# Attention pairs: softmax denominators summed on GpSimd for all key tiles, the first block copied by ScalarE, the last two key tiles' heads merged into one PSUM bank, and the step schedules reordered

A Trainium2 kernel in raw Bass, reviewed for correctness before it was run.

## The reference

~~~python
import numpy as np
import jax
import jax.numpy as jnp
def _softmax(x, axis=-1):
    return jax.nn.softmax(x, axis=axis)
def _gelu(x):
    return jax.nn.gelu(x, approximate=True)
def _silu(x):
    return jax.nn.silu(x)
def _sigmoid(x):
    return jax.nn.sigmoid(x)
def _layernorm(x, axis=-1, eps=1e-05):
    m = jnp.mean(x, axis=axis, keepdims=True)
    v = jnp.var(x, axis=axis, keepdims=True)
    return (x - m) / jnp.sqrt(v + eps)
def _scatter_add(tgt, idx, src, axis=0):
    return tgt.at[idx].add(src)
def _segment_sum(src, seg, n):
    return jax.ops.segment_sum(src, seg, n)
kernel_name = 'mk_prb_d1_jaxref_r2_d10c29'
def setup_inputs(seed: int=0):
    np.random.seed(seed)
    _w = jnp.asarray
    def _L0_attn_setup():
        import jax, jax.numpy as jnp
        import numpy as np
        B, S, D, H = (4, 1024, 512, 16)
        HD = D // H
        key = jax.random.key(seed)
        ks = jax.random.split(key, 5)
        s = 1.0 / np.sqrt(D)
        return {'x': jax.random.normal(ks[0], (B, S, D), dtype=jnp.float32), 'W_attn': jax.random.normal(ks[1], (D, 3 * D), dtype=jnp.float32) * s, 'b_attn': jnp.zeros((3 * D,), dtype=jnp.float32), 'W_proj': jax.random.normal(ks[2], (D, D), dtype=jnp.float32) * s, 'b_proj': jnp.zeros((D,), dtype=jnp.float32)}
    _L0_attn_in = _L0_attn_setup()
    def _L0_ffn_setup():
        import jax, jax.numpy as jnp
        import numpy as np
        BLOCK = 16
        _GRID = jnp.array([0.0, 0.5, 1.0, 1.5, 2.0, 3.0, 4.0, 6.0], dtype=jnp.float32)
        _MID = jnp.array([0.25, 0.75, 1.25, 1.75, 2.5, 3.5, 5.0], dtype=jnp.float32)
        def fp4_quant_dequant(x):
            shape = x.shape
            xb = x.reshape(shape[:-1] + (shape[-1] // BLOCK, BLOCK))
            scale = jnp.max(jnp.abs(xb), axis=-1, keepdims=True) / 6.0
            scale = jnp.maximum(scale, jnp.float32(1e-12))
            xn = xb / scale
            idx = jnp.searchsorted(_MID, jnp.abs(xn))
            q = _GRID[idx] * jnp.sign(xn) * scale
            return q.reshape(shape)
        def fp4_linear(x, w):
            xq = fp4_quant_dequant(x)
            wq = fp4_quant_dequant(w)
            return jnp.einsum('bsk,nk->bsn', xq, wq)
        key = jax.random.key(seed)
        k1, k2, k3, k4 = jax.random.split(key, 4)
        H, I = (512, 1408)
        x = jax.random.normal(k1, (4, 2048, H), dtype=jnp.float32)
        w_gate = jax.random.normal(k2, (I, H), dtype=jnp.float32) * 0.02
        w_up = jax.random.normal(k3, (I, H), dtype=jnp.float32) * 0.02
        w_down = jax.random.normal(k4, (H, I), dtype=jnp.float32) * 0.02
        return {'x': x, 'w_gate': w_gate, 'w_up': w_up, 'w_down': w_down}
    _L0_ffn_in = _L0_ffn_setup()
    _d = {'L0_attn_x': _L0_attn_in['x'], 'L0_attn_W_attn': _L0_attn_in['W_attn'], 'L0_attn_b_attn': _L0_attn_in['b_attn'], 'L0_attn_W_proj': _L0_attn_in['W_proj'], 'L0_attn_b_proj': _L0_attn_in['b_proj'], 'L0_ffn_w_gate': _L0_ffn_in['w_gate'], 'L0_ffn_w_up': _L0_ffn_in['w_up'], 'L0_ffn_w_down': _L0_ffn_in['w_down']}
    _x0 = _d['L0_attn_x']
    _d['L0_attn_x'] = jax.random.normal(jax.random.fold_in(jax.random.key(seed), 1), (8, 1024, 512), dtype=_x0.dtype)
    del _x0
    return _d
def reference(L0_attn_x, L0_attn_W_attn, L0_attn_b_attn, L0_attn_W_proj, L0_attn_b_proj, L0_ffn_w_gate, L0_ffn_w_up, L0_ffn_w_down):
    def _L0_attn_ref(x, W_attn, b_attn, W_proj, b_proj):
        import jax, jax.numpy as jnp
        import numpy as np
        B, S, D, H = (4, 1024, 512, 16)
        HD = D // H
        Bx, Sx, Dx = x.shape
        qkv = x @ W_attn + b_attn
        q, k, v = jnp.split(qkv, 3, axis=-1)
        q = q.reshape(Bx, Sx, H, HD).transpose(0, 2, 1, 3)
        k = k.reshape(Bx, Sx, H, HD).transpose(0, 2, 1, 3)
        v = v.reshape(Bx, Sx, H, HD).transpose(0, 2, 1, 3)
        att = jnp.einsum('bhqd,bhkd->bhqk', q, k) * HD ** (-0.5)
        causal = jnp.tril(jnp.ones((Sx, Sx), dtype=bool))
        att = jnp.where(causal[None, None], att, -jnp.inf)
        att = jax.nn.softmax(att, axis=-1)
        y = jnp.einsum('bhqk,bhkd->bhqd', att, v)
        y = y.transpose(0, 2, 1, 3).reshape(Bx, Sx, Dx)
        return y @ W_proj + b_proj
    def _L0_ffn_ref(x, w_gate, w_up, w_down):
        import jax, jax.numpy as jnp
        import numpy as np
        BLOCK = 16
        _GRID = jnp.array([0.0, 0.5, 1.0, 1.5, 2.0, 3.0, 4.0, 6.0], dtype=jnp.float32)
        _MID = jnp.array([0.25, 0.75, 1.25, 1.75, 2.5, 3.5, 5.0], dtype=jnp.float32)
        def fp4_quant_dequant(x):
            shape = x.shape
            xb = x.reshape(shape[:-1] + (shape[-1] // BLOCK, BLOCK))
            scale = jnp.max(jnp.abs(xb), axis=-1, keepdims=True) / 6.0
            scale = jnp.maximum(scale, jnp.float32(1e-12))
            xn = xb / scale
            idx = jnp.searchsorted(_MID, jnp.abs(xn))
            q = _GRID[idx] * jnp.sign(xn) * scale
            return q.reshape(shape)
        def fp4_linear(x, w):
            xq = fp4_quant_dequant(x)
            wq = fp4_quant_dequant(w)
            return jnp.einsum('bsk,nk->bsn', xq, wq)
        gate = fp4_linear(x, w_gate)
        y = fp4_linear(x, w_up)
        h = jax.nn.silu(gate) * y
        return fp4_linear(h, w_down)
    x = L0_attn_x
    xn = _layernorm(x, axis=-1)
    x = x + _L0_attn_ref(xn, L0_attn_W_attn, L0_attn_b_attn, L0_attn_W_proj, L0_attn_b_proj) + _L0_ffn_ref(xn, L0_ffn_w_gate, L0_ffn_w_up, L0_ffn_w_down)
    return x
_drawn_inputs = setup_inputs
def setup_inputs(seed=0):
    import zlib
    import numpy as np
    out = dict(_drawn_inputs(seed))
    spreads = {'L0_attn_b_attn': (0.0, 0.1), 'L0_attn_b_proj': (0.0, 0.1)}
    factors = {}
    for name, (base, spread) in spreads.items():
        noise = np.random.default_rng([zlib.crc32(name.encode()), seed]).standard_normal(out[name].shape)
        drawn = base * np.exp(spread * noise) if base else spread * noise
        out[name] = jnp.asarray(drawn.astype(out[name].dtype))
    for name, factor in factors.items():
        out[name] = (out[name] * factor).astype(out[name].dtype)
    return out
~~~

## The kernel before

This version passed the check below.

Parts that the change does not touch are left out, as marked.

~~~python
from contextlib import ExitStack
import concourse.bass as bass
from concourse import mybir
P = 128
ALU = mybir.AluOpType
ACT = mybir.ActivationFunctionType
AX = mybir.AxisListType
F32 = mybir.dt.float32
F32R = mybir.dt.float32r
BF16 = mybir.dt.bfloat16
HEADS = 16
EPS = 1e-5
MASKED = -1e30
BLK = 16
ROUND = float(2 ** 22)
TIE = 1.0 - 2.0 ** -24
MIN_SCALE = 1e-12
class Memory:
    def __init__(self, nc):
        self.nc, self.top, self.start = nc, -(-nc.sbuf_base // 32) * 32, {}
    def after(self, name, shape, dt=F32):
        self.start[name] = self.top
# ... lines 23 to 31 left out
def attention(nc, ctx, banks, memory, shared, x, w_attn, b_attn, w_proj, b_proj, w_gate, w_up, w_down, qk_scratch, ones_scratch,
              inv_scratch, acc, wq):
    B, S, D = x.shape
    HD = D // HEADS
    KC = D // P
    ST = S // P
    HG = P // HD
    G = HEADS // HG
    PAIRS = HEADS // 2
    HP = 2 * HD
    QC = 512
    NQ = S // QC
    PER = QC // P
    NQK = 2 * G * NQ
    SCALE = float(HD) ** -0.5
    KS = 3 * HD
    KM = KS + 2
    PARTS = [[(h, max(c * QC, kt * P), (c + 1) * QC - max(c * QC, kt * P))
              for c in reversed(range(NQ)) if (c + 1) * QC > kt * P for h in range(2)] for kt in range(ST)]
    NPARTS = sum(len(parts) for parts in PARTS)
    PART0 = [sum(len(parts) for parts in PARTS[:kt]) for kt in range(ST + 1)]
    ST_RING, SLOTS, XR = 3, 4, 4
    RINGED = 5
    PT0 = {}
    for kt in range(RINGED - 1):
        PT0[kt] = 2 * P * sum(ST - k for k in range(kt))
    PT0[RINGED - 1] = PT0[1]
    PT_COLS = 2 * P * sum(ST - k for k in range(RINGED - 1))
    TAIL0 = {kt: 2 * P * sum(ST - k for k in range(RINGED, kt)) for kt in range(RINGED, ST)}
    TAIL = 2 * P * sum(ST - k for k in range(RINGED, ST))
    def summed(p):
        return RINGED if p < PAIRS - 1 else 3
    SUM_ORDER = [1, 0, 2, 3, 4]
    FREED = {0: 2, 1: 1, 2: 3, 3: 4, 4: 5}
    SUMS = sum(summed(p) for p in range(PAIRS))
    TILES = 2 * ST
    TILE = [(h, q) for h in range(2) for t in range(ST // 2) for q in (ST // 2 + t, ST // 2 - 1 - t)]
    STEPS = ["T T MT P3 P5 T MT S0 S1 T S2 S3 M2 MT M3 P6 DEN P7",
             "S0 S1 S2 T MT T MT M2 T S3 MT M3",
             "S0 S1 T S2 T MT M2 P0 S3 T T MT M3 P1",
             "S0 T T MT S1 S2 S3 M2 P2",
             "S0 M3- M0 MAX T S1 MT M1",
             "S0 T S1 M0 MT M1",
             "S0 T MT M0 P4 S1",
             "S0 S1 M1- M0 M1"]
    VECTOR_STEPS = "R R R Y0 R Y1 DEN R R R R R R R INV R R MAX R R R"
    FLAT = " ".join(STEPS).split()
    EARLY = TILES - FLAT[:FLAT.index("MAX")].count("T")
    AHEAD_OF_ALL = EARLY + FLAT[:FLAT.index("S0")].count("T")
    AFTER_DEN = EARLY + FLAT[:FLAT.index("DEN")].count("T")
    PV_HERE = [int(step[1:]) for u in range(ST) for step in STEPS[u].split() if step[0] == "P" and int(step[1:]) < u]
    PV_LATER = [int(step[1:]) for u in range(ST) for step in STEPS[u].split() if step[0] == "P" and int(step[1:]) >= u]
    PV_AT = {kt: i for i, kt in enumerate(PV_HERE + PV_LATER)}
    def tile_of(n):
        return divmod(TILES + EARLY + n, TILES)
    assert FLAT.count("T") == TILES and sorted(PV_AT) == list(range(ST))
    assert PV_HERE[0] == 0 and (PV_HERE + PV_LATER)[-2:] == [ST - 2, ST - 1]
    AHEAD = 2 * NQ
    QK = [(g, r, c) for c in range(NQ) for g in range(AHEAD // 2) for r in range(2)]
    QK += [(g, r, c) for g in range(AHEAD // 2, G) for r in range(2) for c in range(NQ)]
    GROUP0 = max(i for i, (g, _, _) in enumerate(QK) if g == 0) + 1
    OUT = [*range(ST // 2, ST), *range(ST // 2)]
    PROJ = """QK0 QK1 QK2 T4 QK3 T5 V0 T6 V1 T7 V2 QK4 QK5 V3 V4 V5 QK6 QK7
              QK8 QK9 QK10 QK11 QK12 QK13 QK14 QK15 V6 V7""".split()
    PROJ = [(use.rstrip("0123456789"), int(use.lstrip("TQKV"))) for use in PROJ]
    DENSE = [use for use in PROJ if use[0] != "T"] + [("P", k) for k in range(ST)]
    DN = {use: i for i, use in enumerate(DENSE)}
    ND = len(DENSE)
    assert NQ == 2 and XR == PER and AHEAD == ST - XR and len(QK) == NQK and len(PROJ) == NQK + ST + ST - XR
    assert ND % 2 == 0 and (PAIRS * NPARTS) % ST_RING == 0
    F = w_gate.shape[0]
    FC = F // P
    UNITS = 3 * FC
    PER_BATCH = 4
    GATE, UP, DOWN = range(3)
    LEFT = [(UP, FC - 1), *((DOWN, u) for u in range(B - 1, FC))]
    REST = [(0, FC - B + 1, GATE, B - 1), (FC - B + 1, B - 1, UP, B - 1)]
    assert UNITS == B * PER_BATCH + 1 and D == KC * P and PER_BATCH == 4 and len(LEFT) == PER_BATCH + 1
    NB = D // BLK
    sb = memory.after
    def sem(name):
        return ctx.enter_context(nc.semaphore(name))
# ... lines 114 to 140 left out
    ps_s = banks.enter_context(nc.psum_tensor("ps_s", [P, S], F32))
    ps_st = banks.enter_context(nc.psum_tensor("ps_st", [P, ST_RING, 512], F32))
    ps_y = banks.enter_context(nc.psum_tensor("ps_y", [P, QC], F32))
    ps_dense = banks.enter_context(nc.psum_tensor("ps_dense", [P, 2, 512], F32))
# ... lines 145 to 168 left out
    m_hi, m_lo = sem("a_m_hi"), sem("a_m_lo")
    m_in = sem("a_m_in")
    st_full = sem("a_st_full")
    st_exp = sem("a_st_exp")
    pv_done = sem("a_pv_done")
    den_in = sem("a_den_in")
    inverted = sem("a_inverted")
    inv_out = sem("a_inv_out")
    bias_cols, bias_full, bias_sum = sem("a_bias_cols"), sem("a_bias_full"), sem("a_bias_sum")
    summed_up = sem("a_summed_up")
    den_full = sem("a_den_full")
    den_copy = sem("a_den_copy")
    inv_in = sem("a_inv_in")
    last_inverted = sem("a_last_inverted")
    y_div = sem("a_y_div")
    res_in = [sem(f"a_res_in{i}") for i in range(2)]
    o_res = sem("a_o_res")
    o_sum = sem("a_o_sum")
    o_out = [sem(f"a_o_out{i}") for i in range(2)]
    q_in = [sem(f"a_q_in{i}") for i in range(2)]
    q_chain = sem("a_q_chain")
    q_t, q_abs, q_d, q_q = sem("a_q_t"), sem("a_q_abs"), sem("a_q_d"), sem("a_q_q")
    q_full, q_hi, q_lo = sem("a_q_full"), sem("a_q_hi"), sem("a_q_lo")
    q_out = [sem(f"a_q_out{i}") for i in range(2)]
    wgu_in = sem("a_wgu_in")
    wd_in = sem("a_wd_in")
    ONE = 1
    LOOPED = [*x_in, bn_part, bn_tile, var_eps, rstd, normed, kept, d_full, t_full, t_hi, t_lo, qk_hi, qk_lo, *qk_out,
              v_done, *stack_in, s_full, s_max, m_full, m_hi, m_lo, m_in, st_full, st_exp, pv_done, summed_up, den_full,
              den_copy, den_in, inverted, last_inverted, inv_out, inv_in, y_div, *res_in, o_res, o_sum, *o_out,
              *q_in, q_chain, q_t, q_abs, q_d, q_q, q_full, q_hi, q_lo, *q_out]
    DMA = 16
    LOADS = 7
    LOADS_AFTER = {GROUP0 - 1: LOADS, 6: 1, 7: 1, 8: 1, 9: 1, 10: 2, 11: 1}
    def w_stage(k):
        return pt[:, k * 3 * D:(k + 1) * 3 * D]
    def stack(p):
        s = p % SLOTS
        return stack01[:, s] if s < 2 else arena[:, s - 2]
    def bank(kind, i):
        return ps_dense[:, DN[kind, i] % 2]
    ob, res = rob[:, 0:2], rob[:, 2:4]
    dn = ob[:, 0]
    tail = rob[:, 1:4].rearrange("p a n -> p (a n)")
    def v_head(t, p, h):
        first = (2 * p + h) * HD
        return v[:, t, first:first + HD]
    def sums(h):
        return stage[:, h].rearrange("p a n -> p (a n)")
    def by_tile(a):
        return a.rearrange("p (t n) -> p t n", n=P)
    def exps(kt):
        cols = (ST - kt) * P
        a = pt[:, PT0[kt]:PT0[kt] + 2 * cols] if kt < RINGED else tail[:, TAIL0[kt]:TAIL0[kt] + 2 * cols]
        return a.rearrange("p (h n) -> p h n", h=2)
    def parity_tiles(kt, s):
        return kt + (s - kt) % 2
    def exps_of_parity(kt, h, s):
        return by_tile(exps(kt)[:, h])[:, parity_tiles(kt, s) - kt::2]
    def y_rows(h, s):
        first = (h + 2 * s) * HD
        return slice(first, first + HD)
    def y_cols(kt, s):
        return slice(parity_tiles(kt, s) // 2 * P, QC)
    def scores_bank(p, n):
# ... lines 234 to 238 left out
    def y_bank(p):
        return ps_dense[:, 1] if p % 2 == 0 else ps_y[:, :]
    def den_bank(p):
        return ps_dense[:, 0] if p < PAIRS - 1 else ps_s[:, 0:QC]
    NDEN = PAIRS - 1
    unit_space = [pt[:, i * 5 * D:(i + 1) * 5 * D].rearrange("p (a n) -> p a n", a=5) for i in range(2)]
    unit_scales = [pt[:, 10 * D + i * 3 * NB:10 * D + (i + 1) * 3 * NB].rearrange("p (a n) -> p a n", a=3) for i in range(2)]
    LINKS = 5
# ... lines 247 to 259 left out
    DOWN_READY = FC - 2
    PIECE_AT = [2, 1, 1, 1, 1, 0, 0, 0]
    def beside_projection(final):
        return (3, 4) if final else (2, 3)
    def filled(eng, b, kind, i):
        eng.wait_ge(d_full, ONE + b * ND + DN[kind, i] + 1)
    def x_bank(t):
        return ps_st[:, t % ST_RING]
    TWOS = [("QK", 8, 0), ("QK", 8, 2), ("QK", 9, 1), ("QK", 10, 0), ("QK", 10, 2), ("QK", 11, 1), ("QK", 12, 0), ("QK", 12, 2)]
    BESIDE = {at: [(0, 2 * i), (0, 2 * i + 1)] for i, at in enumerate(TWOS)}
    BESIDE["QK", 13, 1] = "MAX"
    for i, at in enumerate([("QK", 14, 1), ("QK", 15, 1), ("V", 6, 1)]):
        BESIDE[at] = [(1, 2 * i), (1, 2 * i + 1)]
    assert len(TWOS) * 2 == TILES and AHEAD_OF_ALL == 6
    NEEDS = {("QK", i): (c + 1) * PER for i, (_, _, c) in enumerate(QK)}
    NEEDS.update({("V", t): t + 1 for t in range(ST)})
    def batches(eng, body):
        with eng.Fori(0, B - 1) as b:
            body(b, False)
        body(B - 1, True)
    def batches_and_rest(eng, body):
        for first, end, matrix, unit in REST:
            with eng.Fori(first, end) as b:
                body(b, False, (matrix, unit - first))
        body(B - 1, True, None)
    def sync(sp):
# ... lines 286 to 293 left out
        sp.dma_start(bvc[:, :], b_attn[2 * D:3 * D].rearrange("(g p) -> p g", p=P),
                     allow_slow_non_contiguous=True).then_inc(b_load, DMA)
        sp.dma_start(bqk[:, :], b_attn[0:2 * D].rearrange("(g p) -> p g", p=P),
                     allow_slow_non_contiguous=True).then_inc(b_load, DMA)
        sp.dma_start(bp[:, :], b_proj.unsqueeze(0).to_broadcast([P, D])).then_inc(b_load, DMA)
        sp.wait_ge(consts, 1)
        sp.dma_start(ones_scratch.rearrange("o (t n) -> (o t) n", n=HD), ones[0:2 * S // HD, :]).then_inc(ones_out, DMA)
        sp.wait_ge(ones_out, DMA)
        sp.wait_ge(w_lo, KC)
        def load_x(b, t):
            sp.wait_ge(t_hi, ONE + b * ST + max(t - XR + 1, 0))
            sp.dma_start(xs[:, t % XR], x[b, t * P:(t + 1) * P, :]).then_inc(x_in[t % XR], DMA)
        def body(b, final, rest):
# ... lines 307 to 322 left out
            def stack_loads(p):
# ... lines 324 to 328 left out
                return [(p, *load) for load in loads]
            def load(p, dst, src):
                sp.dma_start(dst.bitcast(F32), src).then_inc(stack_in[p % SLOTS], DMA)
            def maxima(p):
                sp.wait_ge(m_lo, ONE + b * PAIRS + p + 1)
                for j in range(2):
                    sp.dma_start(stack(p)[KS + j:KS + j + 1, 0:2].rearrange("o h (t n) -> o h t n", t=ST).bitcast(F32),
                                 mr[:, j].bitcast(F32)).then_inc(m_in, DMA)
            loaded = sp.snap(ONE + b * (PAIRS // SLOTS) * LOADS * DMA)
            for s in range(SLOTS):
                sp.wait_ge(stack_in[s], loaded)
            waiting = stack_loads(0) + stack_loads(1)
            for i, (g, r, c) in enumerate(QK):
                sp.wait_ge(qk_lo, ONE + b * NQK + i + 1)
                sp.dma_start(qk_scratch[r, :, g, :, c * QC:(c + 1) * QC].rearrange("l p n -> p l n"),
                             stage[:, i % 2].bitcast(F32)).then_inc(qk_out[i % 2], DMA)
                if i == GROUP0 - 1:
                    sent = sp.snap(ONE + b * (NQK // 2) * DMA + GROUP0 // 2 * DMA)
                    for h in range(2):
                        sp.wait_ge(qk_out[h], sent)
                for _ in range(LOADS_AFTER.get(i, 0)):
                    load(*waiting.pop(0))
# ... lines 351 to 358 left out
                if i == NQK - 2:
                    maxima(0)
            assert not waiting
            later = stack_loads(2) + stack_loads(3)
            sp.wait_ge(v_done, ONE + b * ST + ST)
            load(*later.pop(LOADS - 1))
            sent = sp.snap(ONE + b * (NQK // 2) * DMA + (NQK // 2) * DMA)
            for h in range(2):
                sp.wait_ge(qk_out[h], sent)
            for args in later:
                load(*args)
# ... lines 370 to 384 left out
            for p in range(PAIRS):
# ... lines 386 to 398 left out
                if p + SLOTS < PAIRS:
                    sp.wait_ge(st_exp, ONE + b * PAIRS * NPARTS + (p + 1) * NPARTS)
                    for args in stack_loads(p + SLOTS):
                        load(*args)
            sp.wait_ge(den_full, ONE + b * PAIRS + PAIRS)
            for i in beside_projection(final):
                load_unit(i)
# ... lines 406 to 411 left out
    def gpsimd(pool):
        pool.memset(ident[:, :], 0.0)
        pool.memset(identb[:, :], 0.0)
        pool.memset(causal[:, :], 0.0)
        pool.memset(mx[:, :], 0.0).then_inc(zeroed, 1)
        pool.memset(eps[:, :], EPS)
        pool.memset(mhalf[:, :], -0.5)
        pool.memset(ones[:, :], 1.0).then_inc(consts, 1)
        pool.wait_ge(zeroed, 1)
        for m in (ident, identb):
            pool.affine_select(out=m[:, :], in_=m[:, :], compare_op=ALU.not_equal, fill=1.0,
                               base=0, pattern=[[-1, P]], channel_multiplier=1)
        pool.affine_select(out=causal[:, :], in_=causal[:, :], compare_op=ALU.is_ge, fill=MASKED,
                           base=0, pattern=[[-1, P]], channel_multiplier=1).then_inc(consts, 1)
        pool.wait_ge(consts, 2)
        def inv_std(b, t, n=1):
            pool.wait_ge(bn_tile, ONE + b * ST + t + n)
            var = mv[:, t:t + n, 1]
            nc.gpsimd.tensor_tensor(var, var, eps[:, :].to_broadcast([P, n]), ALU.add).then_inc(var_eps, n)
            pool.wait_ge(var_eps, ONE + b * ST + t + n)
            nc.gpsimd.tensor_tensor(var, var, mhalf[:, :].to_broadcast([P, n]), ALU.pow).then_inc(rstd, n)
        inv_std(0, 0, XR)
        def body(b, final):
            for t in range(XR, ST):
                inv_std(b, t)
            def x_and_bias(t):
                pool.wait_ge(res_in[t % 2], ONE + b * (ST // 2) * DMA + (t // 2 + 1) * DMA)
                nc.gpsimd.tensor_tensor(res[:, t % 2], res[:, t % 2], bp[:, :], ALU.add).then_inc(o_res, 1)
            def sum_up(p, kt):
                pool.wait_ge(st_exp, ONE + b * PAIRS * NPARTS + p * NPARTS + PART0[kt + 1])
                if kt > 1:
                    pool.wait_ge(summed_up, ONE + b * SUMS + p * RINGED + kt)
                both = stage[:, :, :, :].rearrange("p h a n -> p h (a n)")
                cols = slice(kt * P, S)
                if kt == 0:
                    nc.gpsimd.tensor_tensor(both[:, :, 0:P], exps(0)[:, :, 0:P], ones[:, 0:1].unsqueeze(2).to_broadcast([P, 2, P]),
                                            ALU.mult).then_inc(summed_up, 1)
                elif kt == 1:
                    nc.gpsimd.tensor_tensor(both[:, :, cols], exps(0)[:, :, cols], exps(1), ALU.add).then_inc(summed_up, 1)
                else:
                    nc.gpsimd.tensor_tensor(both[:, :, cols], both[:, :, cols], exps(kt), ALU.add).then_inc(summed_up, 1)
            for i in range(2):
                pool.wait_ge(qk_out[i], ONE + b * (NQK // 2) * DMA + (NQK // 2) * DMA)
            for p in range(PAIRS):
                if p == PAIRS - 1 and not final:
                    inv_std(b + 1, 0, XR)
                if p:
                    pool.wait_ge(den_full, ONE + b * PAIRS + p)
                for kt in SUM_ORDER[:summed(p)]:
                    sum_up(p, kt)
            pool.wait_ge(bias_sum, 1)
            for t in range(ST):
                x_and_bias(t)
        batches(pool, body)
    def vector(dve):
        def stats(b, t):
            dve.wait_ge(x_in[t % XR], ONE + b * (ST // XR) * DMA + (t // XR + 1) * DMA)
            nc.vector.bn_stats(st6[:, t % 2], xs[:, t % XR]).then_inc(bn_part, 1)
# ... lines 470 to 474 left out
        def norm(b, t):
            dve.wait_ge(rstd, ONE + b * ST + t + 1)
            nc.vector.tensor_scalar(xs[:, t % XR], xs[:, t % XR], mv[:, t, 0:1], mv[:, t, 1:2],
                                    ALU.subtract, ALU.mult).then_inc(normed, 1)
        def low_of_x(b, t):
            dve.wait_ge(t_hi, ONE + b * ST + t + 1)
            cols = slice(t * P, (t + 1) * P)
            nc.vector.tensor_tensor(arena[:, 1, :, cols], x_bank(t).rearrange("p (k n) -> p k n", k=KC),
                                    arena[:, 0, :, cols].bitcast(F32), ALU.subtract).then_inc(t_lo, 1)
        def low_of_w(k):
            dve.wait_ge(w_hi, k + 1)
# ... lines 486 to 495 left out
        for k in range(KC):
            nc.vector.tensor_scalar(yt[:, k, 0:P], ident[:, :], 0.0, bvc[:, k:k + 1], ALU.mult, ALU.add).then_inc(bias_cols, 1)
        for t in range(2):
            low_of_x(0, t)
# ... lines 500 to 504 left out
        def body(b, final):
            def row_max(p, n):
                h, q = TILE[n]
                dve.wait_ge(s_full, ONE + b * PAIRS * TILES + p * TILES + n + 1)
                nc.vector.tensor_reduce(mx[:, h * ST + q:h * ST + q + 1], scores_bank(p, n)[:, 0:(q + 1) * P], axis=AX.X,
                                        op=ALU.max, negate=True).then_inc(s_max, 1)
            def split_max(p):
                dve.wait_ge(m_full, ONE + b * PAIRS + p + 1)
                dve.wait_ge(m_in, ONE + b * PAIRS * 2 * DMA + p * 2 * DMA)
                nc.vector.tensor_copy(mr[:, 0], maxima_bank(p)[0:TILES, :]).then_inc(m_hi, 1)
                dve.wait_ge(m_hi, ONE + b * PAIRS + p + 1)
                nc.vector.tensor_tensor(mr[:, 1], maxima_bank(p)[0:TILES, :], mr[:, 0].bitcast(F32),
                                        ALU.subtract).then_inc(m_lo, 1)
            def copy_den(p):
                if p == 0:
                    dve.wait_ge(o_out[0], ONE + b * (ST // 2) * DMA)
                else:
                    dve.wait_ge(y_div, ONE + b * PAIRS * 2 + p * 2)
                dve.wait_ge(den_full, ONE + b * PAIRS + p + 1)
                nc.vector.tensor_copy(dn, den_bank(p)).then_inc(den_copy, 1)
            def invert(p):
                dve.wait_ge(den_in, ONE + b * NDEN * 4 * DMA + (p + 1) * 4 * DMA)
                nc.vector.reciprocal(inv[:, :], den[:, :]).then_inc(inverted, 1)
            def invert_last():
                dve.wait_ge(y_div, ONE + b * PAIRS * 2 + (PAIRS - 1) * 2)
                dve.wait_ge(den_full, ONE + b * PAIRS + PAIRS)
                nc.vector.reciprocal(dn, den_bank(PAIRS - 1)).then_inc(last_inverted, 1)
            def divide(p, halves=(0, 1)):
                dve.wait_ge(pv_done, ONE + b * PAIRS * ST + (p + 1) * ST)
                if p < PAIRS - 1:
                    dve.wait_ge(inv_in, ONE + b * NDEN * 4 * DMA + (p + 1) * 4 * DMA)
# ... lines 536 to 538 left out
                for s in halves:
                    rows = slice(s * HP, (s + 1) * HP)
                    nc.vector.tensor_tensor(by_tile(yt[first:first + HP, p // 2])[:, s::2], by_tile(y_bank(p)[rows]),
                                            by_tile(ob[rows, 0]), ALU.mult).then_inc(y_div, 1)
            def add(k):
                if k >= 2:
# ... lines 545 to 550 left out
            def low_of_qk(i):
                g, r, c = QK[i]
                dve.wait_ge(qk_hi, ONE + b * NQK + i + 1)
                nc.vector.scalar_tensor_tensor(out=stage[:, i % 2, 1].bitcast(F32R), in0=bank("QK", i),
                                               scalar=bqk[:, r * G + g:r * G + g + 1],
                                               in1=stage[:, i % 2, 0], op0=ALU.add,
                                               op1=ALU.subtract).then_inc(qk_lo, 1)
            def v_of(t):
                filled(dve, b, "V", t)
                nc.vector.tensor_copy(v[:, t], bank("V", t)).then_inc(v_done, 1)
            def link(n, step, ins):
                ins.then_inc(q_chain, 1)
# ... lines 563 to 567 left out
            def scale_unit(i):
# ... lines 569 to 574 left out
                link(n, 4, nc.vector.tensor_scalar(sc[:, 2], sc[:, 2], TIE, None, ALU.mult))
                nc.vector.tensor_tensor(in_blocks(t), in_blocks(w), wide(sc[:, 2]), ALU.mult).then_inc(q_t, 1)
            def round_unit(i):
                n = turn(b, i)
# ... lines 579 to 583 left out
                dve.wait_ge(q_d, ONE + n + 1)
                nc.vector.tensor_tensor(in_blocks(t), in_blocks(d), wide(sc[:, 1]), ALU.mult).then_inc(q_q, 1)
            def low_of_unit(i):
                n = turn(b, i)
# ... lines 588 to 682 left out
    def scalar(act):
        for k in range(KC):
            act.wait_ge(w_load[k], DMA)
            nc.scalar.activation(wa[:, 0, k], w_stage(k), ACT.Copy).then_inc(w_hi, 1)
        def high_of_x(b, t):
            act.wait_ge(t_full, ONE + b * ST + t + 1)
            nc.scalar.activation(arena[:, 0, :, t * P:(t + 1) * P],
                                 x_bank(t).rearrange("p (k n) -> p k n", k=KC), ACT.Copy).then_inc(t_hi, 1)
        for t in range(XR):
            high_of_x(0, t)
        act.wait_ge(b_load, 3 * DMA)
        def body(b, final, rest):
            def magnitudes(i):
                n = turn(b, i)
                act.wait_ge(q_t, ONE + n + 1)
                nc.scalar.activation(unit_space[i % 2][:, 2], unit_space[i % 2][:, 1], ACT.Abs, scale=ROUND).then_inc(q_abs, 1)
            def high_of_unit(i):
                n = turn(b, i)
                act.wait_ge(q_out[i % 2], ONE + slot_turns(b, i) * 2 * DMA)
                act.wait_ge(q_full, ONE + n + 1)
                nc.scalar.activation(unit_space[i % 2][:, 3].bitcast(F32R), ps_y[:, :], ACT.Copy).then_inc(q_hi, 1)
            def store_unit(i):
                matrix, u = unit_of(b, rest, i)
# ... lines 706 to 708 left out
            for kind, i in PROJ:
# ... lines 710 to 723 left out
                g, r, _ = QK[i]
                act.wait_ge(qk_out[i % 2], ONE + b * (NQK // 2) * DMA + (i // 2) * DMA)
                filled(act, b, "QK", i)
                nc.scalar.activation(stage[:, i % 2, 0].bitcast(F32R), bank("QK", i), ACT.Identity,
                                     bias=bqk[:, r * G + g:r * G + g + 1]).then_inc(qk_hi, 1)
            def load(k):
                t = OUT[k]
                act.wait_ge(o_sum, ONE + b * ST + max(k - 1, 0))
                act.dma_start(res[:, k % 2], x[b, t * P:(t + 1) * P, :]).then_inc(res_in[k % 2], DMA)
            for i in range(2):
                act.wait_ge(q_out[i], ONE + (slot_turns(b, 2 + i) + (i == 0 and final)) * 2 * DMA)
            if final:
                act.wait_ge(v_done, ONE + b * ST + ST)
                act.wait_ge(qk_lo, ONE + b * NQK + NQK)
            for p in range(PAIRS):
                for kt in range(ST):
                    if kt == RINGED - 1:
                        act.wait_ge(pv_done, ONE + b * PAIRS * ST + p * ST + PV_AT[1] + 1)
                        act.wait_ge(summed_up, ONE + b * SUMS + p * RINGED + FREED[1])
                    elif kt < RINGED and p:
                        last = RINGED - 1 if kt == 1 else kt
                        act.wait_ge(pv_done, ONE + b * PAIRS * ST + (p - 1) * ST + PV_AT[last] + 1)
                        act.wait_ge(summed_up, ONE + b * SUMS + (p - 1) * RINGED + FREED[last])
                    if kt == RINGED:
                        if p:
                            act.wait_ge(den_full, ONE + b * PAIRS + p)
                            act.wait_ge(pv_done, ONE + b * PAIRS * ST + p * ST)
                        else:
                            act.wait_ge(o_sum, ONE + b * ST)
                            act.wait_ge(o_out[1], ONE + b * (ST // 2) * DMA)
                    for i, (h, q, n) in enumerate(PARTS[kt]):
                        w = p * NPARTS + PART0[kt] + i
                        act.wait_ge(st_full, ONE + b * PAIRS * NPARTS + w + 1)
                        nc.scalar.activation(exps(kt)[:, h, q - kt * P:q - kt * P + n], ps_st[:, w % ST_RING, 0:n], ACT.Exp,
                                             scale=SCALE).then_inc(st_exp, 1)
                    if final and kt == PIECE_AT[p]:
                        shared.load_gate_up(act, p)
            if final:
                shared.abs_first(act)
            act.wait_ge(den_full, ONE + b * PAIRS + PAIRS)
            for k in range(2):
                load(k)
            if not final:
                for t in range(XR):
# ... lines 768 to 788 left out
    def tensor(pe):
        pe.wait_ge(consts, 2)
        def transpose_x(b, t):
            pe.wait_ge(t_lo, ONE + b * ST + max(t - ST_RING + 1, 0))
            pe.wait_ge(normed, ONE + b * ST + t + 1)
            for k in range(KC):
# ... lines 795 to 805 left out
        def body(b, final):
# ... lines 807 to 831 left out
            def scores(p, n):
# ... lines 833 to 835 left out
                if n == 0:
                    pe.wait_ge(stack_in[p % SLOTS], ONE + b * (PAIRS // SLOTS) * LOADS * DMA
                               + (p // SLOTS + 1) * LOADS * DMA)
                if p == 1 and n == AHEAD_OF_ALL + (AHEAD_OF_ALL + 1) % 2:
                    pe.wait_ge(v_done, ONE + b * ST + ST - 1)
                if (n == 0 and p == 1) or (n == 1 and p > 1):
                    pe.wait_ge(m_lo, ONE + b * PAIRS + p)
                if p > 1 and n == AFTER_DEN + (AFTER_DEN + 1) % 2:
                    pe.wait_ge(den_copy, ONE + b * NDEN + p - 1)
                pe.wait_ge(s_max, ONE + b * PAIRS * TILES + p * TILES + max(n - 1, 0))
                qs = stack(p)[0:KS, h, q * P:(q + 1) * P]
                for k0 in range(0, keys, 512):
# ... lines 848 to 850 left out
            def mask_scores(p, n):
                h, q = TILE[n]
                nc.tensor.matmul(scores_bank(p, n)[:, q * P:(q + 1) * P], identb[:, :], causal[:, :], start=False,
                                 stop=True).then_inc(s_full, 1)
            def maxima(p):
                pe.wait_ge(s_max, ONE + b * PAIRS * TILES + (p + 1) * TILES)
                nc.tensor.transpose(maxima_bank(p), mx[:, :], ident[:, :]).then_inc(m_full, 1)
            def transpose_unit(i):
                n = turn(b, i)
                pe.wait_ge(q_lo, ONE + n)
                pe.wait_ge(q_q, ONE + n + 1)
                for k in range(KC):
                    last = nc.tensor.transpose(ps_y[:, k * P:(k + 1) * P], unit_space[i % 2][:, 1, k * P:(k + 1) * P],
                                               ident[:, :])
                last.then_inc(q_full, 1)
            def transposed_scores(p, kt, i):
                h, q, n = PARTS[kt][i]
                w = p * NPARTS + PART0[kt] + i
                if (kt, i) == (0, 0):
                    pe.wait_ge(m_in, ONE + b * PAIRS * 2 * DMA + (p + 1) * 2 * DMA)
                if w == ST_RING - 1:
                    pe.wait_ge(s_max, ONE + b * PAIRS * TILES + TILES + AHEAD_OF_ALL)
                pe.wait_ge(st_exp, ONE + b * PAIRS * NPARTS + max(w - ST_RING + 1, 0))
                diagonal = q == kt * P
                last = nc.tensor.matmul(ps_st[:, w % ST_RING, 0:n], stack(p)[0:KM, 2 + h, kt * P:(kt + 1) * P],
                                        stack(p)[0:KM, h, q:q + n], start=True, stop=not diagonal)
                if not diagonal:
                    last.then_inc(st_full, 1)
            def mask_transposed(p, kt, i):
                w = p * NPARTS + PART0[kt] + i
                nc.tensor.matmul(ps_st[:, w % ST_RING, 0:P], causal[:, :], identb[:, :], start=False,
                                 stop=True).then_inc(st_full, 1)
            def times_v(p, kt):
                if kt == 0 and p == 0:
                    pe.wait_ge(v_done, ONE + b * ST + ST)
                elif kt == 0 and p > 1:
                    pe.wait_ge(y_div, ONE + b * PAIRS * 2 + (p - 1) * 2)
                pe.wait_ge(st_exp, ONE + b * PAIRS * NPARTS + p * NPARTS + PART0[kt + 1])
                for s in range(2):
                    if parity_tiles(kt, s) >= ST:
                        continue
                    for h in range(2):
                        last = nc.tensor.matmul(by_tile(y_bank(p)[y_rows(h, s), y_cols(kt, s)]), v_head(kt, p, h),
                                                exps_of_parity(kt, h, s), start=kt == 0, stop=kt == ST - 2 + s)
                last.then_inc(pv_done, 1)
            def denominators(p):
                pe.wait_ge(summed_up, ONE + b * SUMS + p * RINGED + summed(p))
                if p + 2 < PAIRS:
                    pe.wait_ge(s_max, ONE + b * PAIRS * TILES + (p + 2) * TILES + AFTER_DEN // 2 * 2)
                for kt in range(summed(p) - 1, ST):
                    for s in range(2):
                        if parity_tiles(kt, s) >= ST:
                            continue
                        for h in range(2):
                            if kt < summed(p):
                                src, cols = by_tile(sums(h))[:, s::2], slice(0, QC)
                            else:
                                src, cols = exps_of_parity(kt, h, s), y_cols(kt, s)
                            last = nc.tensor.matmul(by_tile(den_bank(p)[y_rows(h, s), cols]), ones[:, :], src,
                                                    start=kt < summed(p), stop=kt == ST - 2 + s)
                last.then_inc(den_full, 1)
            split = 0
            for use in PROJ:
                kind, i = use
                if kind == "T":
                    transpose_x(b, i)
                    continue
                emptied(*use)
                if NEEDS[use] > split:
# ... lines 920 to 1012 left out
def feed_forward(nc, ctx, memory, shared, x, F, acc, wq, out):
    N, D = x.shape
    KC, FC = D // P, F // P
    NT = N // P
    CH = [(f, min(512, F - f)) for f in range(0, F, 512)]
    TR = [(f, min(8, FC - f)) for f in range(0, FC, 8)]
    assert len(CH) == 3 and len(TR) == 2
    X_AT = FC * 3 * 2 // 3
    DMA = 16
    def sem(name):
        return ctx.enter_context(nc.semaphore(name))
# ... lines 1024 to 1042 left out
    ps = ctx.enter_context(nc.psum_tensor("f_ps", [P, 3, 2, 512], F32))
    ps_o = ctx.enter_context(nc.psum_tensor("f_ps_o", [P, D], F32))
    ps_h = ctx.enter_context(nc.psum_tensor("f_ps_h", [P, 512], F32))
    SLOT = [0, 1, 0]
# ... lines 1047 to 1062 left out
    LINKS = 5
    def quantise(chain, base, src, t, d, a, sc, scaled, absed, abs_value, done, free=lambda: None,
                 aside=lambda: None):
        step = [0]
# ... lines 1067 to 1074 left out
        free()
        nc.vector.tensor_tensor(blocks(t), blocks(src), wide(sc[:, 2]), ALU.mult).then_inc(scaled, 1)
        aside()
        nc.vector.wait_ge(absed, abs_value)
# ... lines 1079 to 1081 left out
        nc.vector.wait_ge(done[0], done[1])
        nc.vector.tensor_tensor(blocks(t), blocks(d), wide(sc[:, 1]), ALU.mult).then_inc(done[2], 1)
    x_d, h_d = sem("f_x_d"), sem("f_h_d")
    def ht_bank(n):
        return ps[:, 2].rearrange("p a b -> p (a b)") if n == 0 else ps_h[:, :]
    PIECES = [(0, 0, 5), (0, 5, 5), (0, 10, 5), (0, 15, 7), (1, 0, 2), (1, 2, 8), (1, 10, 8), (1, 18, 4)]
    DOWN_LOADS = 2 * (FC - 2) + 2
# ... lines 1089 to 1306 left out
def layer(nc, x, w_attn, b_attn, w_proj, b_proj, w_gate, w_up, w_down, out):
    B, S, D = x.shape
    groups = D // P
    with ExitStack() as ctx:
        qk_scratch = nc.dram_tensor("qk_scratch", (2, 2, groups, P, S), F32).ap()
        ones_scratch = nc.dram_tensor("ones_scratch", (2, S), F32).ap()
        inv_scratch = nc.dram_tensor("inv_scratch", (2, S), F32).ap()
        acc = nc.dram_tensor("acc_scratch", (B, S, D), F32).ap()
        wq = nc.dram_tensor("wq_scratch", (2, P, 3 * (w_gate.shape[0] // P), D), F32).ap()
# ... lines 1316 to 1341 left out
_INS = ["L0_attn_x", "L0_attn_W_attn", "L0_attn_b_attn", "L0_attn_W_proj", "L0_attn_b_proj",
        "L0_ffn_w_gate", "L0_ffn_w_up", "L0_ffn_w_down"]
def kernel(**inputs):
# ... lines 1345 to 1350 left out
    for name in _INS:
        a = _np.ascontiguousarray(inputs[name])
        arrays[f"in_{name}"] = a
        args.append(nc.dram_tensor(f"in_{name}", a.shape, _mybir.dt.from_np(a.dtype), kind="ExternalInput").ap())
    shape = tuple(inputs["L0_attn_x"].shape)
    args.append(nc.dram_tensor("out_0", shape, _mybir.dt.float32, kind="ExternalOutput").ap())
# ... lines 1357 to 1360 left out
~~~

## The change

The change takes denominator work off TensorE. For every pair but the last, GpSimd now adds the exponentials of all eight key tiles, so the ones-matmul runs once over the finished sums. ScalarE copies the first 128 columns of key tile 0 into the sums buffer, which replaces a GpSimd multiply by one. For key tiles 6 and 7 both heads fit in one 2 KiB bank, so they share one scores slot, one mask matmul and one Exp. The PE and VectorE step lists are rearranged to suit the later denominators.

~~~diff
--- before.py
+++ after.py
@@ -45,10 +45,12 @@
     NQK = 2 * G * NQ
     SCALE = float(HD) ** -0.5
     KS = 3 * HD
     KM = KS + 2
-    PARTS = [[(h, max(c * QC, kt * P), (c + 1) * QC - max(c * QC, kt * P))
-              for c in reversed(range(NQ)) if (c + 1) * QC > kt * P for h in range(2)] for kt in range(ST)]
+    PAIRED = 6
+    PARTS = [[(range(h, h + 1), max(c * QC, kt * P), (c + 1) * QC - max(c * QC, kt * P))
+              for c in reversed(range(NQ)) if (c + 1) * QC > kt * P for h in range(2)] for kt in range(PAIRED)]
+    PARTS += [[(range(2), kt * P, (ST - kt) * P)] for kt in range(PAIRED, ST)]
     NPARTS = sum(len(parts) for parts in PARTS)
     PART0 = [sum(len(parts) for parts in PARTS[:kt]) for kt in range(ST + 1)]
     ST_RING, SLOTS, XR = 3, 4, 4
     RINGED = 5
@@ -59,26 +61,26 @@
     PT_COLS = 2 * P * sum(ST - k for k in range(RINGED - 1))
     TAIL0 = {kt: 2 * P * sum(ST - k for k in range(RINGED, kt)) for kt in range(RINGED, ST)}
     TAIL = 2 * P * sum(ST - k for k in range(RINGED, ST))
     def summed(p):
-        return RINGED if p < PAIRS - 1 else 3
-    SUM_ORDER = [1, 0, 2, 3, 4]
-    FREED = {0: 2, 1: 1, 2: 3, 3: 4, 4: 5}
-    SUMS = sum(summed(p) for p in range(PAIRS))
+        return ST if p < PAIRS - 1 else 3
+    SUM_ORDER = [*range(1, ST)]
+    FREED = {0: 1, 1: 1, 2: 2, 3: 3, 4: 4}
+    SUMS = sum(summed(p) - 1 for p in range(PAIRS))
     TILES = 2 * ST
     TILE = [(h, q) for h in range(2) for t in range(ST // 2) for q in (ST // 2 + t, ST // 2 - 1 - t)]
-    STEPS = ["T T MT P3 P5 T MT S0 S1 T S2 S3 M2 MT M3 P6 DEN P7",
-             "S0 S1 S2 T MT T MT M2 T S3 MT M3",
-             "S0 S1 T S2 T MT M2 P0 S3 T T MT M3 P1",
-             "S0 T T MT S1 S2 S3 M2 P2",
-             "S0 M3- M0 MAX T S1 MT M1",
-             "S0 T S1 M0 MT M1",
-             "S0 T MT M0 P4 S1",
-             "S0 S1 M1- M0 M1"]
-    VECTOR_STEPS = "R R R Y0 R Y1 DEN R R R R R R R INV R R MAX R R R"
+    STEPS = ["T MT T MT S0 S1 T P3 MT T MT S2 S3 T MT M2 M3",
+             "S0 P5 T MT T MT S1 S2 S3 M2 M3 T MT",
+             "S0 DEN P6 P7 P0 S1 T MT S2 S3 T MT M2 M3 T MT P1 T T MT",
+             "S0 S1 P2 S2 M2 S3 M3 MAX",
+             "S0 T MT M0 S1 M1",
+             "S0 T M0 MT S1 T MT M1",
+             "S0 P4 M0",
+             "S0 M0"]
+    VECTOR_STEPS = "R R R R R R R Y0 Y1 DEN R R R R R R INV MAX R R R"
     FLAT = " ".join(STEPS).split()
     EARLY = TILES - FLAT[:FLAT.index("MAX")].count("T")
-    AHEAD_OF_ALL = EARLY + FLAT[:FLAT.index("S0")].count("T")
+    AHEAD_OF_ALL = 6
     AFTER_DEN = EARLY + FLAT[:FLAT.index("DEN")].count("T")
     PV_HERE = [int(step[1:]) for u in range(ST) for step in STEPS[u].split() if step[0] == "P" and int(step[1:]) < u]
     PV_LATER = [int(step[1:]) for u in range(ST) for step in STEPS[u].split() if step[0] == "P" and int(step[1:]) >= u]
     PV_AT = {kt: i for i, kt in enumerate(PV_HERE + PV_LATER)}
@@ -97,9 +99,9 @@
     DENSE = [use for use in PROJ if use[0] != "T"] + [("P", k) for k in range(ST)]
     DN = {use: i for i, use in enumerate(DENSE)}
     ND = len(DENSE)
     assert NQ == 2 and XR == PER and AHEAD == ST - XR and len(QK) == NQK and len(PROJ) == NQK + ST + ST - XR
-    assert ND % 2 == 0 and (PAIRS * NPARTS) % ST_RING == 0
+    assert ND % 2 == 0
     F = w_gate.shape[0]
     FC = F // P
     UNITS = 3 * FC
     PER_BATCH = 4
@@ -174,9 +176,9 @@
     den_in = sem("a_den_in")
     inverted = sem("a_inverted")
     inv_out = sem("a_inv_out")
     bias_cols, bias_full, bias_sum = sem("a_bias_cols"), sem("a_bias_full"), sem("a_bias_sum")
-    summed_up = sem("a_summed_up")
+    summed_up, first_sums = sem("a_summed_up"), sem("a_first_sums")
     den_full = sem("a_den_full")
     den_copy = sem("a_den_copy")
     inv_in = sem("a_inv_in")
     last_inverted = sem("a_last_inverted")
@@ -193,9 +195,9 @@
     wgu_in = sem("a_wgu_in")
     wd_in = sem("a_wd_in")
     ONE = 1
     LOOPED = [*x_in, bn_part, bn_tile, var_eps, rstd, normed, kept, d_full, t_full, t_hi, t_lo, qk_hi, qk_lo, *qk_out,
-              v_done, *stack_in, s_full, s_max, m_full, m_hi, m_lo, m_in, st_full, st_exp, pv_done, summed_up, den_full,
+              v_done, *stack_in, s_full, s_max, m_full, m_hi, m_lo, m_in, st_full, st_exp, pv_done, summed_up, first_sums, den_full,
               den_copy, den_in, inverted, last_inverted, inv_out, inv_in, y_div, *res_in, o_res, o_sum, *o_out,
               *q_in, q_chain, q_t, q_abs, q_d, q_q, q_full, q_hi, q_lo, *q_out]
     DMA = 16
     LOADS = 7
@@ -214,8 +216,10 @@
         first = (2 * p + h) * HD
         return v[:, t, first:first + HD]
     def sums(h):
         return stage[:, h].rearrange("p a n -> p (a n)")
+    def both_sums():
+        return stage[:, :, :, :].rearrange("p h a n -> p h (a n)")
     def by_tile(a):
         return a.rearrange("p (t n) -> p t n", n=P)
     def exps(kt):
         cols = (ST - kt) * P
@@ -269,9 +273,9 @@
     BESIDE = {at: [(0, 2 * i), (0, 2 * i + 1)] for i, at in enumerate(TWOS)}
     BESIDE["QK", 13, 1] = "MAX"
     for i, at in enumerate([("QK", 14, 1), ("QK", 15, 1), ("V", 6, 1)]):
         BESIDE[at] = [(1, 2 * i), (1, 2 * i + 1)]
-    assert len(TWOS) * 2 == TILES and AHEAD_OF_ALL == 6
+    assert len(TWOS) * 2 == TILES and AHEAD_OF_ALL >= EARLY + FLAT[:FLAT.index("S0")].count("T")
     NEEDS = {("QK", i): (c + 1) * PER for i, (_, _, c) in enumerate(QK)}
     NEEDS.update({("V", t): t + 1 for t in range(ST)})
     def batches(eng, body):
         with eng.Fori(0, B - 1) as b:
@@ -439,15 +443,12 @@
                 nc.gpsimd.tensor_tensor(res[:, t % 2], res[:, t % 2], bp[:, :], ALU.add).then_inc(o_res, 1)
             def sum_up(p, kt):
                 pool.wait_ge(st_exp, ONE + b * PAIRS * NPARTS + p * NPARTS + PART0[kt + 1])
                 if kt > 1:
-                    pool.wait_ge(summed_up, ONE + b * SUMS + p * RINGED + kt)
-                both = stage[:, :, :, :].rearrange("p h a n -> p h (a n)")
+                    pool.wait_ge(summed_up, ONE + b * SUMS + p * (ST - 1) + kt - 1)
+                both = both_sums()
                 cols = slice(kt * P, S)
-                if kt == 0:
-                    nc.gpsimd.tensor_tensor(both[:, :, 0:P], exps(0)[:, :, 0:P], ones[:, 0:1].unsqueeze(2).to_broadcast([P, 2, P]),
-                                            ALU.mult).then_inc(summed_up, 1)
-                elif kt == 1:
+                if kt == 1:
                     nc.gpsimd.tensor_tensor(both[:, :, cols], exps(0)[:, :, cols], exps(1), ALU.add).then_inc(summed_up, 1)
                 else:
                     nc.gpsimd.tensor_tensor(both[:, :, cols], both[:, :, cols], exps(kt), ALU.add).then_inc(summed_up, 1)
             for i in range(2):
@@ -456,9 +457,9 @@
                 if p == PAIRS - 1 and not final:
                     inv_std(b + 1, 0, XR)
                 if p:
                     pool.wait_ge(den_full, ONE + b * PAIRS + p)
-                for kt in SUM_ORDER[:summed(p)]:
+                for kt in SUM_ORDER[:summed(p) - 1]:
                     sum_up(p, kt)
             pool.wait_ge(bias_sum, 1)
             for t in range(ST):
                 x_and_bias(t)
@@ -738,25 +739,32 @@
             for p in range(PAIRS):
                 for kt in range(ST):
                     if kt == RINGED - 1:
                         act.wait_ge(pv_done, ONE + b * PAIRS * ST + p * ST + PV_AT[1] + 1)
-                        act.wait_ge(summed_up, ONE + b * SUMS + p * RINGED + FREED[1])
+                        act.wait_ge(summed_up, ONE + b * SUMS + p * (ST - 1) + FREED[1])
                     elif kt < RINGED and p:
                         last = RINGED - 1 if kt == 1 else kt
                         act.wait_ge(pv_done, ONE + b * PAIRS * ST + (p - 1) * ST + PV_AT[last] + 1)
-                        act.wait_ge(summed_up, ONE + b * SUMS + (p - 1) * RINGED + FREED[last])
+                        act.wait_ge(summed_up, ONE + b * SUMS + (p - 1) * (ST - 1) + FREED[last])
                     if kt == RINGED:
                         if p:
                             act.wait_ge(den_full, ONE + b * PAIRS + p)
                             act.wait_ge(pv_done, ONE + b * PAIRS * ST + p * ST)
                         else:
                             act.wait_ge(o_sum, ONE + b * ST)
                             act.wait_ge(o_out[1], ONE + b * (ST // 2) * DMA)
-                    for i, (h, q, n) in enumerate(PARTS[kt]):
+                            for i in range(2):
+                                act.wait_ge(qk_out[i], ONE + b * (NQK // 2) * DMA + (NQK // 2) * DMA)
+                        nc.scalar.activation(both_sums()[:, :, 0:P], exps(0)[:, :, 0:P], ACT.Copy).then_inc(first_sums, 1)
+                    for i, (heads, q, n) in enumerate(PARTS[kt]):
                         w = p * NPARTS + PART0[kt] + i
                         act.wait_ge(st_full, ONE + b * PAIRS * NPARTS + w + 1)
-                        nc.scalar.activation(exps(kt)[:, h, q - kt * P:q - kt * P + n], ps_st[:, w % ST_RING, 0:n], ACT.Exp,
-                                             scale=SCALE).then_inc(st_exp, 1)
+                        if len(heads) == 1:
+                            nc.scalar.activation(exps(kt)[:, heads[0], q - kt * P:q - kt * P + n], ps_st[:, w % ST_RING, 0:n],
+                                                 ACT.Exp, scale=SCALE).then_inc(st_exp, 1)
+                        else:
+                            nc.scalar.activation(exps(kt), ps_st[:, w % ST_RING, 0:2 * n].rearrange("p (h n) -> p h n", h=2),
+                                                 ACT.Exp, scale=SCALE).then_inc(st_exp, 1)
                     if final and kt == PIECE_AT[p]:
                         shared.load_gate_up(act, p)
             if final:
                 shared.abs_first(act)
@@ -863,24 +871,30 @@
                     last = nc.tensor.transpose(ps_y[:, k * P:(k + 1) * P], unit_space[i % 2][:, 1, k * P:(k + 1) * P],
                                                ident[:, :])
                 last.then_inc(q_full, 1)
             def transposed_scores(p, kt, i):
-                h, q, n = PARTS[kt][i]
+                heads, q, n = PARTS[kt][i]
                 w = p * NPARTS + PART0[kt] + i
                 if (kt, i) == (0, 0):
                     pe.wait_ge(m_in, ONE + b * PAIRS * 2 * DMA + (p + 1) * 2 * DMA)
                 if w == ST_RING - 1:
                     pe.wait_ge(s_max, ONE + b * PAIRS * TILES + TILES + AHEAD_OF_ALL)
                 pe.wait_ge(st_exp, ONE + b * PAIRS * NPARTS + max(w - ST_RING + 1, 0))
                 diagonal = q == kt * P
-                last = nc.tensor.matmul(ps_st[:, w % ST_RING, 0:n], stack(p)[0:KM, 2 + h, kt * P:(kt + 1) * P],
-                                        stack(p)[0:KM, h, q:q + n], start=True, stop=not diagonal)
+                for j, h in enumerate(heads):
+                    last = nc.tensor.matmul(ps_st[:, w % ST_RING, j * n:(j + 1) * n], stack(p)[0:KM, 2 + h, kt * P:(kt + 1) * P],
+                                            stack(p)[0:KM, h, q:q + n], start=j == 0, stop=not diagonal)
                 if not diagonal:
                     last.then_inc(st_full, 1)
             def mask_transposed(p, kt, i):
+                heads, _, n = PARTS[kt][i]
                 w = p * NPARTS + PART0[kt] + i
-                nc.tensor.matmul(ps_st[:, w % ST_RING, 0:P], causal[:, :], identb[:, :], start=False,
-                                 stop=True).then_inc(st_full, 1)
+                if len(heads) == 1:
+                    nc.tensor.matmul(ps_st[:, w % ST_RING, 0:P], causal[:, :], identb[:, :], start=False,
+                                     stop=True).then_inc(st_full, 1)
+                else:
+                    nc.tensor.matmul(ps_st[:, w % ST_RING, 0:2 * n].rearrange("p (h n) -> p h n", h=2)[:, :, 0:P], causal[:, :],
+                                     identb[:, :].unsqueeze(1).to_broadcast([P, 2, P]), start=False, stop=True).then_inc(st_full, 1)
             def times_v(p, kt):
                 if kt == 0 and p == 0:
                     pe.wait_ge(v_done, ONE + b * ST + ST)
                 elif kt == 0 and p > 1:
@@ -893,22 +907,23 @@
                         last = nc.tensor.matmul(by_tile(y_bank(p)[y_rows(h, s), y_cols(kt, s)]), v_head(kt, p, h),
                                                 exps_of_parity(kt, h, s), start=kt == 0, stop=kt == ST - 2 + s)
                 last.then_inc(pv_done, 1)
             def denominators(p):
-                pe.wait_ge(summed_up, ONE + b * SUMS + p * RINGED + summed(p))
+                pe.wait_ge(summed_up, ONE + b * SUMS + p * (ST - 1) + summed(p) - 1)
+                pe.wait_ge(first_sums, ONE + b * PAIRS + p + 1)
                 if p + 2 < PAIRS:
                     pe.wait_ge(s_max, ONE + b * PAIRS * TILES + (p + 2) * TILES + AFTER_DEN // 2 * 2)
-                for kt in range(summed(p) - 1, ST):
+                for s in range(2):
+                    for h in range(2):
+                        last = nc.tensor.matmul(by_tile(den_bank(p)[y_rows(h, s)]), ones[:, :], by_tile(sums(h))[:, s::2],
+                                                start=True, stop=summed(p) == ST)
+                for kt in range(summed(p), ST):
                     for s in range(2):
                         if parity_tiles(kt, s) >= ST:
                             continue
                         for h in range(2):
-                            if kt < summed(p):
-                                src, cols = by_tile(sums(h))[:, s::2], slice(0, QC)
-                            else:
-                                src, cols = exps_of_parity(kt, h, s), y_cols(kt, s)
-                            last = nc.tensor.matmul(by_tile(den_bank(p)[y_rows(h, s), cols]), ones[:, :], src,
-                                                    start=kt < summed(p), stop=kt == ST - 2 + s)
+                            last = nc.tensor.matmul(by_tile(den_bank(p)[y_rows(h, s), y_cols(kt, s)]), ones[:, :],
+                                                    exps_of_parity(kt, h, s), start=False, stop=kt == ST - 2 + s)
                 last.then_inc(den_full, 1)
             split = 0
             for use in PROJ:
                 kind, i = use
~~~

## The check

The check is the build for the chip, then a run in the instruction-level simulator with its race detector on. The run must end, and the outputs must be finite and agree with the reference within bounds. The ways it can end:

A. it passes
B. a data race: two accesses to the same memory (SBUF, PSUM or DRAM) that nothing orders, a PSUM bank conflict among them
C. a semaphore race: a wait that different increments can meet, or an increment or clear that is not ordered with a wait and can change what the wait sees
D. deadlock or hang: instructions wait on each other for ever, whether the build finds the cycle, the simulator stops, or the run times out
E. NaN or inf turns up in an output or on the way
F. wrong values: finite, but they differ from the reference by more than the check allows
G. a read of memory that was never written or still holds another tile's data, or an access out of bounds
H. the build refuses the kernel: no space, an operand or instruction that the hardware rules do not allow, or a check of the builder such as low-precision accumulation
I. the chip stops the program with an error

## The review, before the run

Sizes: ST=8, PAIRS=8, TILES=16. `PARTS` has lengths 4,4,4,4,2,2,1,1, so NPARTS is 22 and PART0 is 0,4,8,12,16,18,20,21,22.

**Merged scores bank.** For kt=6, n=256 and 2n=512, exactly one bank. For kt=7, 2n=256. Head 0 uses `start=j == 0`, which clears the written bits of the whole bank. Head 1 then finds clear bits in disjoint columns and overwrites, an idiom the Trainium skill's PSUM page allows. The mask uses `start=False` on columns already written, with a [P,2,128] output and a matching broadcast `identb`. `st_full` rises once, from the mask, and one Exp raises `st_exp` once. The STEPS entries "S0 P4 M0" and "S0 M0" match one part each.

**Scores ring.** 8·22=176 is not a multiple of 3, and the assert on that is gone. `w` restarts at 0 each batch, and `max(w-ST_RING+1,0)` makes w=0..2 wait for every Exp of the earlier batch. The slot mismatch across batches is therefore harmless. The x transposes on the same banks are safe if they follow the last `times_v`, which waits for all 22 parts; that call site is not shown.

**Sums buffer.** GpSimd writes columns from 128 on, and ScalarE writes 0:128, so they are disjoint.
- Before the copy, ScalarE waits `den_full >= p`, so the previous reader is done. For p=0 it waits both `qk_out` totals, so staging DMAs are finished.
- The copy reads `exps(0)`, written by ScalarE itself. The wait at kt=4 on `pv_done` for P0 and P1 orders it, since P0 waited `st_exp` for kt=0.
- The next overwrite of `exps(0)` follows the copy on the same engine. It also follows a `st_full` whose matmul waited on Exps issued after the copy.
- `denominators` waits both `summed_up` and `first_sums`.

**Counts.** `summed_up` rises 7 times per pair for p<7 and twice for p=7, so SUMS=51. The bases p·7 and the last wait 49+2=51 agree. FREED {0:1,1:1,2:2,3:3,4:4} matches the order 1..7. `first_sums` rises 8 times per batch, is waited as b·8+p+1, and is in LOOPED.

**Exps reuse.** kt=4 reuses kt=1's space after P1 and the first sum. The next pair's kt=1 waits P4 (PV_AT 3) and four sums. The tail is rewritten only after `den_full` (which now covers GpSimd's reads) and all PVs of the previous pair.

**Schedule.** There are 16 T. Thirteen precede MAX, so EARLY=3. Eight precede DEN, so AFTER_DEN=11.
- DEN waits for tiles 0..9. VectorE does seven R (tiles 3..9) before Y0 Y1 DEN, exactly enough.
- Tile 11 is the first odd tile after DEN and waits `den_copy`. Nothing ahead of DEN needs tile 10's maximum.
- Y divides pair p-2, whose PV and inverse were finished a loop earlier. P0 waits for it after DEN, so there is no cycle.
- The PV order is 0,1,2,4,3,5,6,7 as before, and the PV asserts hold.
- GpSimd's last sum for p-1 needs only Exps already issued, so DEN cannot wait on itself.

**Skipped tiles.** AHEAD_OF_ALL stays 6, matching the six pair-1 tiles in `BESIDE`. Only two T precede S0 now, so the third T of pair 0 must also be skipped. The skip code is not shown; it must go by tile number.

**Drain after pair 7.** The first two `res` loads wait for pair 7's last PVs only through `den_full`. The old list had P7 after DEN, so a drain in list order would already have raced there; the hidden drain must finish the PVs first, so moving P6 does not matter.

**Numerics.** The terms are the same and only the fp32 summation order changes. For p=7 the matmuls for kt 3..7 still accumulate with the proper `stop`. `den_bank(p)[y_rows(h, s)]` indexes as `y_bank(p)[rows]` already does.

Least trusted: head 1's `start=False` matmul into columns whose stale bits head 0 must have cleared, then the hidden skip of early T steps.

A 77%, B 6%, C 2%, D 5%, E 1%, F 4%, G 2%, H 3%, I 0%.

Forecast: A.

## The result

The version passed the check. It also gave the right result on a Trainium2 chip.

## Which parts matter

Each of these was run through the same check:

- the change without its part at lines 460 to 746 (from `for kt in SUM_ORDER[:summed(p)]:`) of the kernel before: failed with a data race ("RaceCondition: Single-core race (core 0) / WRITE(pt_55) without proper synchronization with prior op READ(pt_55) which is Pool instruction #33, but this WRITE is only synchronized with Pool instructions through #32. / Prior Instruction I-1468 :  PL TensorTensor wait:S[a_st_exp]>=R[Pool_tmp_1465] out=[dt.float32@stage_53_set+128:[[2048, 128], [1024, 2], [1, 896]]] in=[dt.float32@pt_55_set+128:[[6656, 128], [1024, 2], [1, 896]], dt.float32@pt_55_set+2048:[[6656, 128], [1, 1792]]] op=AluOpType.add  update:S[a_summed_up]++1")
- the change without its part at lines 754 to 876 (from `for i, (h, q, n) in enumerate(PARTS[kt]):`) of the kernel before: was refused by the build ("ValueError: Slice must be None, int, slice, DynSlice, or RuntimeValue /   line 1343, in _: attend[3](act) /   line 789, in scalar: batches_and_rest(act, body)")
- the change without its part at lines 880 to 910 (from `w = p * NPARTS + PART0[kt] + i`) of the kernel before: deadlocked ("DeadlockException: Deadlock detected! / simulate(): machine quiescent with 7 timeline(s) still parked — deadlock: /   core 0 I-1466: parked on SemWait { wait: SyncWait { sync_type: semaphore, id: 151, ant_name: Some("a_den_full"), wait_mode: sem_ge_reg, wait_value: None, wait_reg: Some("Pool_tmp_1462") }, receive_overhead_ns: 8 }")

## Why

**The sum count.** GpSimd now makes seven sums per pair for pairs 0 to 6 and two for pair 7, so SUMS is 7·7 + 2 = 51 per batch. Every wait on `summed_up` for pair p has to count from `p * (ST - 1)`, which is 7p, and ask for no more sums than that pair makes. One run breaks the base and another the count within the pair.

With lines 460 to 746 put back, ScalarE's base is `p * RINGED`, or 5p. At kt=4 of pair 1 it then waits for 5 + 1 = 6 sums. It needs 8: seven of pair 0 and the first of pair 1, which reads `exps(1)`. Key tile 4 reuses that space (`PT0[RINGED - 1] = PT0[1]`).

The reported reader fits. It writes 896 columns from 128 and reads `pt` at 128 and at 2048, and `PT0[1]` is 2·128·8 = 2048, so it is a kt=1 sum. The report gives neither the writer's address nor its pair. Counting makes pair 1's kt=4 the first short wait in ScalarE's order.

With lines 880 to 910 put back, `denominators(0)` waits for 0·5 + 8 = 8 sums, but pair 0 supplies seven. On PE this wait stands before the matmuls that raise `den_full`. On GpSimd, `pool.wait_ge(den_full, ONE + b * PAIRS + p)` stands before pair 1's first sum, which would be the eighth. PE therefore waits for GpSimd and GpSimd for PE, and the report shows an instruction parked on `a_den_full`.

**Two writers of the sums buffer.** ScalarE writes columns 0:128 of `stage` and GpSimd writes from 128 on. For later pairs, `act.wait_ge(den_full, ONE + b * PAIRS + p)` orders the copy after the previous pair's reader. For pair 0 the added `qk_out` waits order it after the staging DMAs. `pe.wait_ge(first_sums, ONE + b * PAIRS + p + 1)` orders PE's read after the copy. Dropping that last wait would leave PE's read of those columns with no direct wait on the copy (not run).

**The copy's source.** The `pv_done` wait at kt=4 covers P0, which itself waited on the Exps of key tile 0. The next pair's first scores matmul waits for 20 of this pair's 22 Exps. Parts 18 and 19 are issued after the copy, so the copy precedes the overwrite of `exps(0)`.

**The merged bank.** Key tile 6 fills 2·256 = 512 fp32 columns, exactly one bank. `start=j == 0` clears the bank's written bits once, so head 1 overwrites its own columns and the mask then adds to both heads. `start=True` for head 1 would clear head 0's bits. By the Trainium skill's PSUM page the mask would then overwrite head 0's first 128 columns instead of adding (not run).

**One shape on both sides.** `PARTS` now carries a range of heads. With lines 754 to 876 put back, that range is used as an index and the build refuses it. This shows the pieces depend on each other, but it says nothing about ordering.

**The ring without its assert.** Now 8·22 = 176 is not a multiple of 3. `w` restarts at 0 each batch, and `max(w - ST_RING + 1, 0)` makes the first three parts wait for every Exp of the batches before.

**Not settled.** The new `STEPS`, the `qk_out` waits and the mask over both heads were not removed singly. The third run stopped in a deadlock, so its old mask was never judged by values. How the skipped early T steps and the drain after the last pair are coded lies in lines left out; the pass covers them only as a whole.

## On a chip

A simulator pass leaves open whether real PSUM bits treat head 1's `start=False` matmul and the strided mask as modelled. The PSUM page of the Trainium skill supports the idiom, and the stated Trainium2 run gave the right result, which closes the question for that run only.

## The review in hindsight

The forecast was right. The step that decided it was the count: "`summed_up` rises 7 times per pair for p<7 and twice for p=7, so SUMS=51", followed by a check of the bases and the last wait. Both runs that got past the build broke on `summed_up`: the first on ScalarE's base, the third on PE's target for pair 0, where the old and new bases are both 0.

The argument that the copy of key tile 0 comes before its overwrite also holds when counted: 20 Exps awaited, with parts 18 and 19 issued after the copy.

The ranking "Least trusted: head 1's `start=False` matmul" names a place the review had already closed from the code and the PSUM rule; no run tested it singly. The two runs that got past the build broke on the sum count, which three engines share. The drain paragraph inferred safety from the old version's pass; the run bears it out, but the printed lines alone did not prove it.

## What to carry to other kernels

When a change alters how often a semaphore rises per trip, recompute the per-trip base and the count within the trip in every wait on every engine, with numbers for trip 0 and trip 1. In these runs a base left too small for the buffer's writer gave a data race, and a target left too large for the consumer gave a deadlock. When two accumulation groups are open at once in the same bank and 32-partition quadrants, check that no matmul after the first one issued there clears the written bits, that the first one reaches every quadrant the later ones use, and that the groups' columns are disjoint; the PSUM page gives the rule per bank and quadrant.
